# A change to a kernel

A Trainium2 kernel in raw Bass. Each change is traced through the code before it is run; then its result is given, and at the end why.

## The inputs

From the reference program:

~~~python
kernel_name = 'mk_adj_preln_d1_adj_r2_3eb7bd'
_drawn_inputs = setup_inputs
def setup_inputs(seed: int=0):
    np.random.seed(seed)
    _w = jnp.asarray
    def _rec_inputs():
        import jax
        import jax.numpy as jnp
        _gk = jax.random.key(seed)
        x = -0.0002928 + 1 * jax.random.normal(jax.random.fold_in(_gk, 1), (4096, 256), jnp.float32)
        _w = (1.0 + jnp.arange(4096, dtype=jnp.float32)) ** (-0.5)
        _w = _w / _w.mean()
        _pij = jnp.clip(0.000976562 * _w[:, None] * _w[None, :], 0.0, 1.0)
        _a = jax.random.uniform(jax.random.fold_in(_gk, 2), (4096, 4096)) < _pij
        adj = _a.astype(jnp.int32)
        return (x, adj)
    x, adj = _rec_inputs()
    def _L0_gnn_setup():
        import jax, jax.numpy as jnp
        import numpy as np
        N, D_IN, D_OUT = (4096, 256, 256)
        key = jax.random.key(seed)
        ks = jax.random.split(key, 8)
        scale_in = 1.0 / np.sqrt(D_IN)
        scale_cat = 1.0 / np.sqrt(2 * D_OUT)
        return {'x': jax.random.normal(ks[0], (N, D_IN), dtype=jnp.float32), 'adj': jax.random.randint(ks[1], (N, N), 0, 2, dtype=jnp.int32), 'W_self': jax.random.uniform(ks[2], (D_IN, D_OUT), jnp.float32, -scale_in, scale_in), 'b_self': jax.random.uniform(ks[3], (D_OUT,), jnp.float32, -scale_in, scale_in), 'W_nb': jax.random.uniform(ks[4], (D_IN, D_OUT), jnp.float32, -scale_in, scale_in), 'b_nb': jax.random.uniform(ks[5], (D_OUT,), jnp.float32, -scale_in, scale_in), 'W_comb': jax.random.uniform(ks[6], (2 * D_OUT, D_OUT), jnp.float32, -scale_cat, scale_cat), 'b_comb': jax.random.uniform(ks[7], (D_OUT,), jnp.float32, -scale_cat, scale_cat)}
    _L0_gnn_all = _L0_gnn_setup()
    _L0_gnn_in = {k: v for k, v in _L0_gnn_all.items() if k in ('W_self', 'b_self', 'W_nb', 'b_nb', 'W_comb', 'b_comb')}
    del _L0_gnn_all
    return {'x': x, 'adj': adj, 'L0_gnn_W_self': _L0_gnn_in['W_self'], 'L0_gnn_b_self': _L0_gnn_in['b_self'], 'L0_gnn_W_nb': _L0_gnn_in['W_nb'], 'L0_gnn_b_nb': _L0_gnn_in['b_nb'], 'L0_gnn_W_comb': _L0_gnn_in['W_comb'], 'L0_gnn_b_comb': _L0_gnn_in['b_comb']}
def setup_inputs(seed=0):
    import zlib
    import numpy as np
    out = dict(_drawn_inputs(seed))
    spreads = {}
    factors = {'L0_gnn_b_self': 5.977, 'L0_gnn_b_nb': 5.284, 'L0_gnn_b_comb': 3.14}
    for name, (base, spread) in spreads.items():
        noise = np.random.default_rng([zlib.crc32(name.encode()), seed]).standard_normal(out[name].shape)
        drawn = base * np.exp(spread * noise) if base else spread * noise
        out[name] = jnp.asarray(drawn.astype(out[name].dtype))
    for name, factor in factors.items():
        out[name] = (out[name] * factor).astype(out[name].dtype)
    return out
~~~

## The kernel

This version passes the check below. Parts that the changes do not touch are left out, as marked.

~~~python
from contextlib import ExitStack
import concourse.bass as bass
from concourse import mybir
ALU = mybir.AluOpType
ACT = mybir.ActivationFunctionType
F32 = mybir.dt.float32
F16 = mybir.dt.float16
I32 = mybir.dt.int32
P = 128
EPS = 1e-5
LIMIT = 1024.0
H_SCALE = 1024.0
MAGNITUDE = 0x7FFFFFFF
EXPONENT = 0x7F800000
INVERSE = 254 << 23
TINY = 1e-30
STEEP = 32.0
WARM_UP = 12
PAIRS = 16
GROUPS = 8
BLOCKS = 4
UNITS = BLOCKS * GROUPS
COLS = 512
RAWS = 4
RING = 3
A11, A12, A21, A22, S1, S4, S2, S3 = range(8)
T1, T2, T3, T4, B21, B22, B11, B12 = range(8)
P1, P6, P7, P5, P2, P4, P3 = range(7)
PRODUCTS = ((P1, A11, B11), (P6, S2, T2), (P7, S3, T3), (P5, S1, T1), (P2, A12, B21), (P4, A22, T4), (P3, S4, B22))
BOTTOM_FIRST = ((1, 0), (1, 1), (0, 0), (0, 1))
def gnn_kernel(nc, x_nat, x_t, adj_t, w_self_t, w_nb_t, w_comb, b_hidden, b_comb, out):
    D = 256
    KC = D // P
    rd_dram = nc.dram_tensor("rd_dram", (BLOCKS, 2, COLS), F32, kind="Internal").ap()
    with ExitStack() as ctx:
        def sb(name, shape, dt):
            return ctx.enter_context(nc.sbuf_tensor(name, shape, dt))
        def psum(name):
            return ctx.enter_context(nc.psum_tensor(name, [P, COLS], F32))
        def sem(name):
            return ctx.enter_context(nc.semaphore(name))
        xs = sb("xs", [P, GROUPS, 1024], F32)
        ops = sb("ops", [P, 7, PAIRS, 2, P], F16)
        ops_b12 = sb("ops_b12", [P, 2, 2, 2, P], F16)
        raw = sb("raw", [P, RAWS, 4 * COLS], I32)
        mask = sb("mask", [P, RING, 8, 2 * COLS], F16)
        parts = sb("parts", [P, 2, 8, 2, P], F32)
        h_t = sb("h_t", [P, 2, 2, 2, 2, 2, P], F16)
        counts = sb("counts", [P, 2, COLS], F16)
        counts_pair = sb("counts_pair", [P, 2, COLS], F16)
        ws_split = sb("ws_split", [P, 2, KC, D], F16)
        wn = sb("wn", [P, KC, D], F32)
# ... lines 53 to 70 left out
        ones_column = sb("ones_column", [P, 1], F16)
# ... lines 72 to 77 left out
        stage = mask[:, RING - 1, :, :].rearrange("p s n -> p (s n)").bitcast(F32)
# ... lines 79 to 86 left out
        late = parts[:, :, :, :, :].rearrange("p r o s n -> p (r o s n)")
        x_out = late[:, 0:2048].rearrange("p (h e n) -> p h e n", h=2, e=2)
        comb_1 = late[:, 2048:2560]
        comb_2 = late[:, 2560:3072]
        comb_3 = late[:, 3072:3584]
        comb_4 = late[:, 3584:4096]
        chunks = ((comb_1, comb_3), (comb_2, comb_4))
        rdeg_wide = h_t[:, 0].rearrange("p d e s q n -> p (d e s q n)").bitcast(F32).rearrange("p (e n) -> p e n", e=2)
        bank = [psum(f"bank{i}") for i in range(7)]
        misc = psum("misc")
        def nb_bank(b, k):
            return misc if b < BLOCKS - 1 or k == 0 else bank[(P1, P6, P7)[k - 1]]
        ps_wn, ps_ws, ps_colsum, ps_cols = (bank[P7], bank[P5]), (bank[P2], bank[P4]), bank[P3], misc
# ... lines 100 to 104 left out
        ht_landed = [sem(f"ht_landed{i}") for i in range(2)]
        xt_landed = sem("xt_landed")
# ... lines 107 to 116 left out
        wn_ready = sem("wn_ready")
        abs_ready = sem("abs_ready")
        colsum_ready = sem("colsum_ready")
        share_ready = sem("share_ready")
# ... lines 121 to 138 left out
        h_ready = sem("h_ready")
        t1_ready = sem("t1_ready")
        t2_ready = sem("t2_ready")
        t_ready = sem("t_ready")
        high_ready = sem("high_ready")
        low_ready = sem("low_ready")
        converted = sem("converted")
        s1_ready = sem("s1_ready")
        s2_ready = sem("s2_ready")
        s3_ready = sem("s3_ready")
        s4_ready = sem("s4_ready")
        pair_counted = sem("pair_counted")
        counted = sem("counted")
        unit_done = sem("unit_done")
# ... lines 153 to 155 left out
        product_done = [sem(f"product_done{i}") for i in range(6)]
# ... lines 157 to 159 left out
        p1_ready = sem("p1_ready")
        u2_ready = sem("u2_ready")
        u3_ready = sem("u3_ready")
        u4_ready = sem("u4_ready")
        c22_ready = sem("c22_ready")
        c11_ready = sem("c11_ready")
        c21_ready = sem("c21_ready")
        c12_ready = sem("c12_ready")
        scaled_ready = sem("scaled_ready")
# ... lines 169 to 173 left out
        def _(sp):
            def load_x(g):
                sp.dma_start(xs[:, g, :], x_nat[g]).then_inc(x_landed[g], 16)
            def load_raw(step):
                if step >= RAWS:
                    sp.wait_ge(converted, step - RAWS + 1)
                sp.dma_start(raw[:, step % RAWS, :], adj_t[step]).then_inc(raw_landed[step % RAWS], 16)
            wc_dram = w_comb.rearrange("(c p) n -> p c n", p=P)
            load_x(0)
            sp.dma_start(wn_t, w_nb_t.rearrange("(c p) n -> p c n", p=P)).then_inc(wn_landed, 16)
            sp.dma_start(wc[:, KC:2 * KC, :], wc_dram[:, KC:2 * KC, :]).then_inc(wn_landed, 16)
            load_x(1)
            sp.dma_start(ws_t, w_self_t.rearrange("(c p) n -> p c n", p=P)).then_inc(ws_landed, 16)
            sp.dma_start(wc[:, 0:KC, :], wc_dram[:, 0:KC, :]).then_inc(ws_landed, 16)
            sp.dma_start(b_cols[:, :], b_hidden).then_inc(biases_landed, 16)
            sp.dma_start(b_comb_cols[:, :], b_comb).then_inc(biases_landed, 16)
            load_raw(0)
            load_raw(1)
            load_x(2)
            load_raw(2)
            load_x(3)
            load_raw(3)
            for g in range(4, GROUPS):
                load_x(g)
            for step in range(RAWS, 2 * UNITS):
                load_raw(step)
        @block.gpsimd
        def _(pool):
            def normaliser(g):
                pool.wait_ge(moments_ready, g + 1)
                m = moments[:, g]
                nc.gpsimd.tensor_tensor(mean_sum[:], m[:, :, 1], m[:, :, 4], ALU.add)
# ... lines 206 to 237 left out
            nc.gpsimd.memset(first[0:1, :], 1.0).then_inc(first_ready, 1)
            pool.wait_ge(first_ready, 1)
            for g in range(GROUPS):
                normaliser(g)
            pool.wait_ge(low_ready, GROUPS)
            pool.dma_start(x_out, x_t[0]).then_inc(xt_landed, 16)
            for b in range(BLOCKS):
                pool.wait_ge(rdeg_ready, b + 1)
                pool.dma_start(rd_dram[b].rearrange("e (p c) -> p e c", p=P),
                               rdeg[:, :].rearrange("p (e c) -> p e c", e=2)).then_inc(rd_stored, 16)
                if b == 0:
                    pool.wait_ge(self_done, GROUPS - 1)
                pool.wait_ge(rd_stored, 16 * (b + 1))
                pool.dma_start(rdeg_wide, rd_dram[b:b + 1].rearrange("b e n -> b (e n)").broadcast_to([P, 2 * COLS])
                               .rearrange("p (e n) -> p e n", e=2)).then_inc(rd_landed, 16)
                for k, (side, half) in enumerate(BOTTOM_FIRST):
                    pool.wait_ge(out_ready, 4 * b + k + 1)
                    pool.dma_start(out[b][:, half, side, :], x_out[:, half, side, :]).then_inc(stored, 16)
                pool.wait_ge(stored, 64 * (b + 1))
                if b < BLOCKS - 1:
                    pool.dma_start(x_out, x_t[b + 1]).then_inc(xt_landed, 16)
        @block.scalar
        def _(act):
            def normalise(g):
                act.wait_ge(shift_ready, g + 1)
                if g >= 2:
                    act.wait_ge(low_ready, g - 1)
                for s in range(2):
                    for side in range(2):
                        k = 2 * s + side
                        o = B21 if side else B11
                        last = nc.scalar.activation(
                            parts[:, g % 2, o:o + 2, s, :],
                            xs[:, g, k * D:(k + 1) * D].rearrange("p (h n) -> p h n", h=2), ACT.Relu,
                            bias=shift[:, g, k:k + 1], scale=rstd[:, g, k:k + 1])
                last.then_inc(h_ready, 1)
            def take_high(g):
                act.wait_ge(t_ready, g + 1)
                if g >= 2:
                    act.wait_ge(ht_landed[g % 2], 64 * (g // 2))
                nc.scalar.copy(ops[:, :, 2 * g:2 * g + 2, 0, :], parts[:, g % 2, 0:7, :, :])
                nc.scalar.copy(ops_b12[:, g % 2, :, 0, :], parts[:, g % 2, B12, :, :]).then_inc(high_ready, 1)
            def transpose_h(g):
                act.wait_ge(low_ready, g + 1)
                if g >= 2:
                    act.wait_ge(self_done, g - 1)
                for half, side, o in ((0, 0, B11), (1, 0, B12), (0, 1, B21), (1, 1, B22)):
                    source = ops_b12[:, g % 2] if o == B12 else ops[:, o, 2 * g:2 * g + 2, :, :]
                    act.dma_start_transpose(h_t[:, g % 2, half, side].rearrange("p s q n -> p (s q) n"),
                                            source.rearrange("p s q n -> p (s q n)")).then_inc(ht_landed[g % 2], 16)
            def convert(step):
                u, s = step // 2, step % 2
                act.wait_ge(raw_landed[step % RAWS], 16 * (step // RAWS + 1))
                if u >= RING:
                    act.wait_ge(unit_done, u - RING + 1)
                if u == RING - 1:
                    act.wait_ge(ws_ready, 1)
                    act.wait_ge(cols_ready, 2)
                nc.scalar.activation(mask[:, u % RING, A11:A22 + 1, s * COLS:(s + 1) * COLS],
                                     raw[:, step % RAWS, :].rearrange("p (q n) -> p q n", q=4), ACT.Sigmoid,
                                     bias=steep_bias[:], scale=2 * STEEP).then_inc(converted, 1)
            def take_self(g, half):
                act.wait_ge(self_done, g + 1) if half else act.wait_ge(self_half_done, g + 1)
                nc.scalar.activation(xs[:, g, half * COLS:(half + 1) * COLS], misc[:, :], ACT.Identity,
                                     bias=bias[:, half:half + 1], scale=unscale_cols[:, half:half + 1]
                                     ).then_inc(s_ready, 1)
            def take_p1(b):
                act.wait_ge(product_done[P1], b + 1)
                nc.scalar.copy(comb_1, bank[P1][:, :]).then_inc(p1_ready, 1)
            act.wait_ge(steep_ready, 1)
            nc.scalar.activation(unscale_cols[:, 0:1], steep_bias[:], ACT.Sigmoid)
            act.wait_ge(wn_folded, 1)
            for c in range(KC):
                last = nc.scalar.copy(wn[:, c, :], ps_wn[c][:, 0:D])
# ... lines 312 to 330 left out
            for u in range(GROUPS, UNITS):
# ... lines 332 to 334 left out
                if u % GROUPS == 1:
                    take_p1(u // GROUPS - 1)
# ... lines 337 to 341 left out
            take_p1(BLOCKS - 1)
        @block.vector
        def _(dve):
            def take_moments(g):
                dve.wait_ge(x_landed[g], 16)
                for k in range(4):
                    last = nc.vector.bn_stats(moments[:, g, k, :], xs[:, g, k * D:(k + 1) * D])
                last.then_inc(moments_ready, 1)
            def b_side(g):
                f = parts[:, g % 2]
                dve.wait_ge(h_ready, g + 1)
                nc.vector.tensor_tensor(f[:, T1], f[:, B12], f[:, B11], ALU.subtract).then_inc(t1_ready, 1)
                nc.vector.tensor_tensor(f[:, T3], f[:, B22], f[:, B12], ALU.subtract)
                dve.wait_ge(t1_ready, g + 1)
                nc.vector.tensor_tensor(f[:, T2], f[:, B22], f[:, T1], ALU.subtract).then_inc(t2_ready, 1)
                dve.wait_ge(t2_ready, g + 1)
                nc.vector.tensor_tensor(f[:, T4], f[:, B21], f[:, T2], ALU.subtract).then_inc(t_ready, 1)
            def take_low(g):
                dve.wait_ge(high_ready, g + 1)
                t = slice(2 * g, 2 * g + 2)
                nc.vector.tensor_tensor(ops[:, :, t, 1, :], parts[:, g % 2, 0:7, :, :], ops[:, :, t, 0, :], ALU.subtract)
                nc.vector.tensor_tensor(ops_b12[:, g % 2, :, 1, :], parts[:, g % 2, B12, :, :],
                                        ops_b12[:, g % 2, :, 0, :], ALU.subtract).then_inc(low_ready, 1)
            def a_side(u):
                m = mask[:, u % RING]
                dve.wait_ge(converted, 2 * u + 2)
                nc.vector.tensor_tensor(m[:, S1], m[:, A21], m[:, A22], ALU.add).then_inc(s1_ready, 1)
                nc.vector.tensor_tensor(m[:, S3], m[:, A11], m[:, A21], ALU.subtract).then_inc(s3_ready, 1)
                dve.wait_ge(s1_ready, u + 1)
                nc.vector.tensor_tensor(m[:, S2], m[:, S1], m[:, A11], ALU.subtract).then_inc(s2_ready, 1)
                dve.wait_ge(s2_ready, u + 1)
                nc.vector.tensor_tensor(m[:, S4], m[:, A12], m[:, S2], ALU.subtract).then_inc(s4_ready, 1)
                first_of_block = u % GROUPS == 0
                target = counts if first_of_block else counts_pair
                if first_of_block and u > 0:
                    dve.wait_ge(deg_summed, u // GROUPS)
                dve.wait_ge(s4_ready, u + 1)
                nc.vector.tensor_tensor(target[:, :, :], m[:, S1:S4 + 1, 0:COLS], m[:, S1:S4 + 1, COLS:2 * COLS],
                                        ALU.add).then_inc(pair_counted, 1)
                dve.wait_ge(pair_counted, u + 1)
                if not first_of_block:
                    nc.vector.tensor_tensor(counts[:, :, :], counts[:, :, :], counts_pair[:, :, :],
                                            ALU.add).then_inc(counted, 1)
            def degree(b):
                dve.wait_ge(deg_summed, b + 1)
                nc.vector.tensor_scalar(deg[:], misc[:, 0:8], 1.0, H_SCALE, ALU.max, ALU.mult).then_inc(deg_taken, 1)
                dve.wait_ge(deg_taken, b + 1)
                if b > 0:
                    dve.wait_ge(rd_stored, 16 * b)
                nc.vector.reciprocal(rdeg[:], deg[:]).then_inc(rdeg_ready, 1)
            def combine(b):
                def done(i):
                    dve.wait_ge(product_done[i], b + 1)
                dve.wait_ge(p1_ready, b + 1)
                done(P6)
                nc.vector.tensor_tensor(comb_3, bank[P6][:, :], comb_1, ALU.add).then_inc(u2_ready, 1)
                done(P7)
                dve.wait_ge(u2_ready, b + 1)
                nc.vector.tensor_tensor(comb_2, bank[P7][:, :], comb_3, ALU.add).then_inc(u3_ready, 1)
                done(P5)
                dve.wait_ge(u3_ready, b + 1)
                nc.vector.tensor_tensor(comb_4, bank[P5][:, :], comb_2, ALU.add).then_inc(c22_ready, 1)
                nc.vector.tensor_tensor(comb_3, bank[P5][:, :], comb_3, ALU.add).then_inc(u4_ready, 1)
                done(P2)
                nc.vector.tensor_tensor(comb_1, bank[P2][:, :], comb_1, ALU.add).then_inc(c11_ready, 1)
                done(P4)
                dve.wait_ge(c22_ready, b + 1)
                nc.vector.tensor_tensor(comb_2, bank[P4][:, :], comb_2, ALU.add).then_inc(c21_ready, 1)
                dve.wait_ge(unit_done, GROUPS * (b + 1))
                dve.wait_ge(u4_ready, b + 1)
                nc.vector.tensor_tensor(comb_3, bank[P3][:, :], comb_3, ALU.add).then_inc(c12_ready, 1)
            def scale(b):
                dve.wait_ge(rd_landed, 16 * (b + 1))
                dve.wait_ge(c22_ready, b + 1)
                nc.vector.tensor_tensor(comb_4, comb_4, rdeg_wide[:, 1, :], ALU.mult).then_inc(scaled_ready, 1)
                dve.wait_ge(c21_ready, b + 1)
                nc.vector.tensor_tensor(comb_2, comb_2, rdeg_wide[:, 1, :], ALU.mult).then_inc(scaled_ready, 1)
                dve.wait_ge(c11_ready, b + 1)
                nc.vector.tensor_tensor(comb_1, comb_1, rdeg_wide[:, 0, :], ALU.mult).then_inc(scaled_ready, 1)
                dve.wait_ge(c12_ready, b + 1)
                nc.vector.tensor_tensor(comb_3, comb_3, rdeg_wide[:, 0, :], ALU.mult).then_inc(scaled_ready, 1)
            def finish(b, k):
                side, half = BOTTOM_FIRST[k]
                own = xs[:, 2 * b:2 * b + 2, half * COLS + side * D:half * COLS + (side + 1) * D]
                target = x_out[:, half, side, :]
                dve.wait_ge(nb_done, 4 * b + k + 1)
                nc.vector.tensor_tensor(own, nb_bank(b, k)[:, :].rearrange("p (g n) -> p g n", g=2), own,
                                        ALU.add).then_inc(pre_ready, 1)
                dve.wait_ge(xt_landed, 16 * (b + 1))
                dve.wait_ge(pre_ready, 4 * b + k + 1)
                nc.vector.scalar_tensor_tensor(out=target.rearrange("p (g n) -> p g n", g=2), in0=own, scalar=0.0,
                                               in1=target.rearrange("p (g n) -> p g n", g=2),
                                               op0=ALU.max, op1=ALU.add).then_inc(out_ready, 1)
# ... lines 435 to 439 left out
            for c in range(KC):
                last = nc.vector.tensor_scalar(abs_ws[:, c, :].bitcast(I32), ps_ws[c][:, 0:D].bitcast(I32),
                                               MAGNITUDE, None, ALU.bitwise_and)
            last.then_inc(abs_ready, 1)
            b_side(0)
            dve.wait_ge(colsum_ready, 1)
            nc.vector.tensor_scalar(share, ps_colsum[:, 0:D], TINY, 1.0 / LIMIT,
                                    ALU.max, ALU.mult).then_inc(share_ready, 1)
            dve.wait_ge(share_ready, 1)
            nc.vector.tensor_scalar(unscale.bitcast(I32), share.bitcast(I32), EXPONENT, None,
                                    ALU.bitwise_and).then_inc(unscale_ready, 1)
# ... lines 451 to 461 left out
            nc.vector.tensor_scalar(unscale_cols[:, :], ps_cols[:, 2:4], 1.0 / H_SCALE, None,
                                    ALU.mult).then_inc(cols_ready, 1)
            dve.wait_ge(ws_high_ready, 1)
            nc.vector.tensor_tensor(ws_split[:, 1], ws_scaled, ws_split[:, 0], ALU.subtract).then_inc(ws_ready, 1)
            for u in range(GROUPS):
                if u + 1 < GROUPS:
                    b_side(u + 1)
                a_side(u)
# ... lines 470 to 473 left out
            for b in range(BLOCKS):
                if b < BLOCKS - 1:
                    a_side(GROUPS * (b + 1))
                degree(b)
                combine(b)
                if b < BLOCKS - 1:
                    a_side(GROUPS * (b + 1) + 1)
                scale(b)
                for k in range(4):
                    if b < BLOCKS - 1:
                        a_side(GROUPS * (b + 1) + 2 + k)
                    finish(b, k)
                if b < BLOCKS - 1:
                    a_side(GROUPS * (b + 1) + 6)
                    a_side(GROUPS * (b + 1) + 7)
        @block.tensor
        def _(pe):
            def fold(w_t, offset, target, c):
                for m in range(KC):
                    last = nc.tensor.matmul(target[c][:, 0:D], w_t[:, m, c * P:(c + 1) * P], wc[:, offset + m, :],
                                            start=(m == 0), stop=(m == KC - 1))
                return last
            def product(u, i):
                p, slot, o = PRODUCTS[i]
                b, g = u // GROUPS, u % GROUPS
                for s in range(2):
                    t = 2 * g + s
                    for part in range(2):
                        last = nc.tensor.matmul(bank[p][:, :], ops[:, o, t, part, :],
                                                mask[:, u % RING, slot, s * COLS:(s + 1) * COLS],
                                                start=(g == 0 and s == 0 and part == 0),
                                                stop=(g == GROUPS - 1 and s == 1 and part == 1))
                if p == P3:
                    last.then_inc(unit_done, 1)
                elif g == GROUPS - 1:
                    last.then_inc(product_done[p], 1)
            def self_half(g, half):
                for c in range(KC):
                    for part in range(2):
                        for w_part in range(2):
                            last = nc.tensor.matmul(
                                misc[:, :], ws_split[:, w_part, c, half * P:(half + 1) * P],
                                h_t[:, g % 2, c, :, :, part, :].rearrange("p e s n -> p (e s) n"),
                                start=(c == 0 and part == 0 and w_part == 0),
                                stop=(c == KC - 1 and part == 1 and w_part == 1))
                last.then_inc(self_done if half else self_half_done, 1)
            def degrees(b):
                pe.wait_ge(pair_counted, GROUPS * (b + 1))
                pe.wait_ge(counted, (GROUPS - 1) * (b + 1))
                for side in range(2):
                    for c in range(4):
                        target = misc[:, 4 * side + c:4 * side + c + 1]
                        last = nc.tensor.matmul(target, counts[:, 0, c::4], ones_column[:], start=True, stop=(side == 1))
                        if side == 0:
                            last = nc.tensor.matmul(target, counts[:, 1, c::4], ones_column[:], start=False, stop=True)
                last.then_inc(deg_summed, 1)
            def neighbours(b, k):
                side, half = BOTTOM_FIRST[k]
                for c in range(KC):
                    last = nc.tensor.matmul(nb_bank(b, k)[:, :], wn[:, c, half * P:(half + 1) * P], chunks[side][c],
                                            start=(c == 0), stop=(c == KC - 1))
                last.then_inc(nb_done, 1)
            pe.wait_ge(ones_ready, 1)
            for _ in range(WARM_UP):
# ... lines 538 to 557 left out
            for half in range(2):
                last = nc.tensor.matmul(ps_cols[:, 2 + half:3 + half], unscale[:, half * P:(half + 1) * P], first[:],
                                        start=True, stop=True)
            last.then_inc(cols_summed, 1)
            pe.wait_ge(column_ready, 1)
            for u in range(UNITS):
                b, g = u // GROUPS, u % GROUPS
                def begin(i, taken):
                    if b > 0 and g == 0:
                        pe.wait_ge(taken, b)
                    product(u, i)
                pe.wait_ge(converted, 2 * u + 2)
                if b == 0:
                    pe.wait_ge(low_ready, g + 1)
                begin(0, p1_ready)
                pe.wait_ge(s2_ready, u + 1)
                begin(1, u2_ready)
                if 1 <= u <= GROUPS:
                    pe.wait_ge(ht_landed[(u - 1) % 2], 64 * ((u - 1) // 2 + 1))
                    if u == 1:
                        pe.wait_ge(ws_ready, 1)
# ... lines 579 to 584 left out
                if u == 0:
                    pe.wait_ge(wn_ready, 1)
                pe.wait_ge(s3_ready, u + 1)
                begin(2, u3_ready)
                if b > 0 and 2 <= g <= 5:
                    k = g - 2
                    if k == 0:
                        pe.wait_ge(scaled_ready, 4 * b - 2)
                        if b == 1:
                            pe.wait_ge(s_ready, 2 * GROUPS)
# ... lines 595 to 598 left out
                    if k == 2:
                        pe.wait_ge(scaled_ready, 4 * b)
                    neighbours(b - 1, k)
                pe.wait_ge(s1_ready, u + 1)
                begin(3, u4_ready)
                if u == 0:
                    pe.wait_ge(ws_scaled_ready, 1)
                begin(4, c11_ready)
# ... lines 607 to 609 left out
                begin(5, c21_ready)
                pe.wait_ge(s4_ready, u + 1)
                if u == 0:
                    pe.wait_ge(share_ready, 1)
# ... lines 614 to 619 left out
                if b > 0 and g == 0:
                    pe.wait_ge(c12_ready, b)
                product(u, 6)
            for k in range(4):
                pe.wait_ge(scaled_ready, 4 * BLOCKS - (2 if k < 2 else 0))
                neighbours(BLOCKS - 1, k)
def kernel(x, adj, L0_gnn_W_self, L0_gnn_b_self, L0_gnn_W_nb, L0_gnn_b_nb, L0_gnn_W_comb, L0_gnn_b_comb):
# ... lines 627 to 630 left out
    N, D = x.shape
    KC = D // P
    x_nat = x.reshape(2, GROUPS, 2, P, D).transpose(1, 3, 2, 0, 4).reshape(GROUPS, P, 4 * D)
    x_t = x.reshape(2, BLOCKS, COLS, KC, P).transpose(1, 4, 3, 0, 2)
# ... lines 635 to 648 left out
    ins = [nc.dram_tensor(name, a.shape, mybir.dt.from_np(a.dtype), kind="ExternalInput").ap()
           for name, a in arrays.items()]
    out = nc.dram_tensor("out", (BLOCKS, P, KC, 2, COLS), F32, kind="ExternalOutput").ap()
# ... lines 652 to 655 left out
~~~

## The check

Each version is built for the chip and then run in the instruction-level simulator with its race detector on. The run must end, and the outputs must be finite and agree with the reference within bounds. A version can fail by a data race, a semaphore race, a deadlock, NaN or inf, wrong values, a read of memory that it has not written, or a refusal by the build. The simulator fills memory that was never written with NaN and refuses most reads of bytes that still belong to an earlier tile. The race detector takes semaphore waits and drains, with what follows from them, as order. Queue order serves between TensorE's matmuls and transposes, except in the row-tile case below; on another engine it does not order a compute instruction's write after an earlier compute instruction's read, whatever the distance. It also counts as data races, when nothing orders them, two engines on one PSUM bank and 32-partition quadrant, reads included; two matmuls from different row tiles of one tiling mode into one bank and quadrant; and two Pool instructions in which different Q7 cores both read or both write the same 16 partitions, the cores being counted from each operand's start partition. A wait on an engine's compute instruction covers its earlier compute instructions. Most reads of SBUF or PSUM bytes last written under another tensor's name are refused, padding included.

## Change 1, to the kernel above

~~~diff
--- before.py
+++ after.py
@@ -21,13 +21,11 @@
 BLOCKS = 4
 UNITS = BLOCKS * GROUPS
 COLS = 512
-RAWS = 4
-RING = 3
-A11, A12, A21, A22, S1, S4, S2, S3 = range(8)
-T1, T2, T3, T4, B21, B22, B11, B12 = range(8)
-P1, P6, P7, P5, P2, P4, P3 = range(7)
-PRODUCTS = ((P1, A11, B11), (P6, S2, T2), (P7, S3, T3), (P5, S1, T1), (P2, A12, B21), (P4, A22, T4), (P3, S4, B22))
-BOTTOM_FIRST = ((1, 0), (1, 1), (0, 0), (0, 1))
+RAWS = 6
+RING = 4
+A11, A12, A21, A22 = range(4)
+QUARTERS = ((1, 0), (1, 1), (0, 0), (0, 1))
+BANKS = 7
 def gnn_kernel(nc, x_nat, x_t, adj_t, w_self_t, w_nb_t, w_comb, b_hidden, b_comb, out):
     D = 256
     KC = D // P
@@ -40,12 +38,14 @@
         def sem(name):
             return ctx.enter_context(nc.semaphore(name))
         xs = sb("xs", [P, GROUPS, 1024], F32)
-        ops = sb("ops", [P, 7, PAIRS, 2, P], F16)
-        ops_b12 = sb("ops_b12", [P, 2, 2, 2, P], F16)
+        ops = sb("ops", [P, 2, 2, PAIRS, 2, P], F16)
         raw = sb("raw", [P, RAWS, 4 * COLS], I32)
-        mask = sb("mask", [P, RING, 8, 2 * COLS], F16)
-        parts = sb("parts", [P, 2, 8, 2, P], F32)
+        mask = sb("mask", [P, RING, 4, 2 * COLS], F16)
+        parts = sb("parts", [P, 2, 2, 2, 2, P], F32)
+        x_out = sb("x_out", [P, 2, 2, COLS], F32)
+        scaled = sb("scaled", [P, 4, COLS], F32)
         h_t = sb("h_t", [P, 2, 2, 2, 2, 2, P], F16)
+        sides = sb("sides", [P, 2, 2 * COLS], F16)
         counts = sb("counts", [P, 2, COLS], F16)
         counts_pair = sb("counts_pair", [P, 2, COLS], F16)
         ws_split = sb("ws_split", [P, 2, KC, D], F16)
@@ -75,7 +75,7 @@
         unscale_cols = sb("unscale_cols", [P, KC], F32)
         deg = sb("deg", [P, 8], F32)
         rdeg = sb("rdeg", [P, 8], F32)
-        stage = mask[:, RING - 1, :, :].rearrange("p s n -> p (s n)").bitcast(F32)
+        stage = mask[:, 1:RING, :, :].rearrange("p r s n -> p (r s n)").bitcast(F32)
         ws_t = stage[:, 0:512].rearrange("p (c n) -> p c n", c=KC)
         wn_t = stage[:, 512:1024].rearrange("p (c n) -> p c n", c=KC)
         wc = stage[:, 1024:2048].rearrange("p (c n) -> p c n", c=2 * KC)
@@ -84,19 +84,14 @@
         share = stage[:, 3072:3328]
         unscale = stage[:, 3328:3584]
         rescale = stage[:, 3584:3840]
-        late = parts[:, :, :, :, :].rearrange("p r o s n -> p (r o s n)")
-        x_out = late[:, 0:2048].rearrange("p (h e n) -> p h e n", h=2, e=2)
-        comb_1 = late[:, 2048:2560]
-        comb_2 = late[:, 2560:3072]
-        comb_3 = late[:, 3072:3584]
-        comb_4 = late[:, 3584:4096]
-        chunks = ((comb_1, comb_3), (comb_2, comb_4))
         rdeg_wide = h_t[:, 0].rearrange("p d e s q n -> p (d e s q n)").bitcast(F32).rearrange("p (e n) -> p e n", e=2)
-        bank = [psum(f"bank{i}") for i in range(7)]
+        bank = [psum(f"bank{i}") for i in range(BANKS)]
         misc = psum("misc")
+        def sum_bank(b, k):
+            return bank[(4 * b + k) % BANKS]
         def nb_bank(b, k):
-            return misc if b < BLOCKS - 1 or k == 0 else bank[(P1, P6, P7)[k - 1]]
-        ps_wn, ps_ws, ps_colsum, ps_cols = (bank[P7], bank[P5]), (bank[P2], bank[P4]), bank[P3], misc
+            return misc if b < BLOCKS - 1 or k == 0 else bank[k + 1]
+        ps_wn, ps_ws, ps_colsum, ps_cols = (bank[2], bank[3]), (bank[4], bank[5]), bank[6], misc
         x_landed = [sem(f"x_landed{g}") for g in range(GROUPS)]
         wn_landed = sem("wn_landed")
         ws_landed = sem("ws_landed")
@@ -137,34 +132,20 @@
         rstd_ready = sem("rstd_ready")
         shift_ready = sem("shift_ready")
         h_ready = sem("h_ready")
-        t1_ready = sem("t1_ready")
-        t2_ready = sem("t2_ready")
-        t_ready = sem("t_ready")
         high_ready = sem("high_ready")
         low_ready = sem("low_ready")
         converted = sem("converted")
-        s1_ready = sem("s1_ready")
-        s2_ready = sem("s2_ready")
-        s3_ready = sem("s3_ready")
-        s4_ready = sem("s4_ready")
+        sides_counted = sem("sides_counted")
         pair_counted = sem("pair_counted")
         counted = sem("counted")
         unit_done = sem("unit_done")
         self_done = sem("self_done")
         self_half_done = sem("self_half_done")
         s_ready = sem("s_ready")
-        product_done = [sem(f"product_done{i}") for i in range(6)]
+        block_done = [sem(f"block_done{i}") for i in range(3)]
         deg_summed = sem("deg_summed")
         deg_taken = sem("deg_taken")
         rdeg_ready = sem("rdeg_ready")
-        p1_ready = sem("p1_ready")
-        u2_ready = sem("u2_ready")
-        u3_ready = sem("u3_ready")
-        u4_ready = sem("u4_ready")
-        c22_ready = sem("c22_ready")
-        c11_ready = sem("c11_ready")
-        c21_ready = sem("c21_ready")
-        c12_ready = sem("c12_ready")
         scaled_ready = sem("scaled_ready")
         nb_done = sem("nb_done")
         pre_ready = sem("pre_ready")
@@ -195,7 +176,7 @@
             load_raw(3)
             for g in range(4, GROUPS):
                 load_x(g)
-            for step in range(RAWS, 2 * UNITS):
+            for step in range(4, 2 * UNITS):
                 load_raw(step)
         @block.gpsimd
         def _(pool):
@@ -240,7 +221,7 @@
             for g in range(GROUPS):
                 normaliser(g)
             pool.wait_ge(low_ready, GROUPS)
-            pool.dma_start(x_out, x_t[0]).then_inc(xt_landed, 16)
+            pool.dma_start(x_out[:, :, :, :], x_t[0]).then_inc(xt_landed, 16)
             for b in range(BLOCKS):
                 pool.wait_ge(rdeg_ready, b + 1)
                 pool.dma_start(rd_dram[b].rearrange("e (p c) -> p e c", p=P),
@@ -250,12 +231,12 @@
                 pool.wait_ge(rd_stored, 16 * (b + 1))
                 pool.dma_start(rdeg_wide, rd_dram[b:b + 1].rearrange("b e n -> b (e n)").broadcast_to([P, 2 * COLS])
                                .rearrange("p (e n) -> p e n", e=2)).then_inc(rd_landed, 16)
-                for k, (side, half) in enumerate(BOTTOM_FIRST):
+                for k, (side, half) in enumerate(QUARTERS):
                     pool.wait_ge(out_ready, 4 * b + k + 1)
                     pool.dma_start(out[b][:, half, side, :], x_out[:, half, side, :]).then_inc(stored, 16)
                 pool.wait_ge(stored, 64 * (b + 1))
                 if b < BLOCKS - 1:
-                    pool.dma_start(x_out, x_t[b + 1]).then_inc(xt_landed, 16)
+                    pool.dma_start(x_out[:, :, :, :], x_t[b + 1]).then_inc(xt_landed, 16)
         @block.scalar
         def _(act):
             def normalise(g):
@@ -265,32 +246,31 @@
                 for s in range(2):
                     for side in range(2):
                         k = 2 * s + side
-                        o = B21 if side else B11
                         last = nc.scalar.activation(
-                            parts[:, g % 2, o:o + 2, s, :],
+                            parts[:, g % 2, side, :, s, :],
                             xs[:, g, k * D:(k + 1) * D].rearrange("p (h n) -> p h n", h=2), ACT.Relu,
                             bias=shift[:, g, k:k + 1], scale=rstd[:, g, k:k + 1])
                 last.then_inc(h_ready, 1)
             def take_high(g):
-                act.wait_ge(t_ready, g + 1)
-                if g >= 2:
-                    act.wait_ge(ht_landed[g % 2], 64 * (g // 2))
-                nc.scalar.copy(ops[:, :, 2 * g:2 * g + 2, 0, :], parts[:, g % 2, 0:7, :, :])
-                nc.scalar.copy(ops_b12[:, g % 2, :, 0, :], parts[:, g % 2, B12, :, :]).then_inc(high_ready, 1)
+                act.wait_ge(h_ready, g + 1)
+                for side in range(2):
+                    last = nc.scalar.copy(ops[:, side, :, 2 * g:2 * g + 2, 0, :], parts[:, g % 2, side])
+                last.then_inc(high_ready, 1)
             def transpose_h(g):
                 act.wait_ge(low_ready, g + 1)
                 if g >= 2:
                     act.wait_ge(self_done, g - 1)
-                for half, side, o in ((0, 0, B11), (1, 0, B12), (0, 1, B21), (1, 1, B22)):
-                    source = ops_b12[:, g % 2] if o == B12 else ops[:, o, 2 * g:2 * g + 2, :, :]
-                    act.dma_start_transpose(h_t[:, g % 2, half, side].rearrange("p s q n -> p (s q) n"),
-                                            source.rearrange("p s q n -> p (s q n)")).then_inc(ht_landed[g % 2], 16)
+                for side in range(2):
+                    for half in range(2):
+                        act.dma_start_transpose(h_t[:, g % 2, half, side].rearrange("p s q n -> p (s q) n"),
+                                                ops[:, side, half, 2 * g:2 * g + 2].rearrange("p s q n -> p (s q n)")
+                                                ).then_inc(ht_landed[g % 2], 16)
             def convert(step):
                 u, s = step // 2, step % 2
                 act.wait_ge(raw_landed[step % RAWS], 16 * (step // RAWS + 1))
                 if u >= RING:
                     act.wait_ge(unit_done, u - RING + 1)
-                if u == RING - 1:
+                if u == 1:
                     act.wait_ge(ws_ready, 1)
                     act.wait_ge(cols_ready, 2)
                 nc.scalar.activation(mask[:, u % RING, A11:A22 + 1, s * COLS:(s + 1) * COLS],
@@ -301,9 +281,6 @@
                 nc.scalar.activation(xs[:, g, half * COLS:(half + 1) * COLS], misc[:, :], ACT.Identity,
                                      bias=bias[:, half:half + 1], scale=unscale_cols[:, half:half + 1]
                                      ).then_inc(s_ready, 1)
-            def take_p1(b):
-                act.wait_ge(product_done[P1], b + 1)
-                nc.scalar.copy(comb_1, bank[P1][:, :]).then_inc(p1_ready, 1)
             act.wait_ge(steep_ready, 1)
             nc.scalar.activation(unscale_cols[:, 0:1], steep_bias[:], ACT.Sigmoid)
             act.wait_ge(wn_folded, 1)
@@ -332,14 +309,11 @@
                 convert(2 * u)
                 if u == GROUPS:
                     take_self(u - 2, 0)
-                if u % GROUPS == 1:
-                    take_p1(u // GROUPS - 1)
                 if u == GROUPS + 1:
                     take_self(u - 2, 0)
                 convert(2 * u + 1)
                 if u < GROUPS + 2:
                     take_self(u - 2, 1)
-            take_p1(BLOCKS - 1)
         @block.vector
         def _(dve):
             def take_moments(g):
@@ -347,36 +321,23 @@
                 for k in range(4):
                     last = nc.vector.bn_stats(moments[:, g, k, :], xs[:, g, k * D:(k + 1) * D])
                 last.then_inc(moments_ready, 1)
-            def b_side(g):
-                f = parts[:, g % 2]
-                dve.wait_ge(h_ready, g + 1)
-                nc.vector.tensor_tensor(f[:, T1], f[:, B12], f[:, B11], ALU.subtract).then_inc(t1_ready, 1)
-                nc.vector.tensor_tensor(f[:, T3], f[:, B22], f[:, B12], ALU.subtract)
-                dve.wait_ge(t1_ready, g + 1)
-                nc.vector.tensor_tensor(f[:, T2], f[:, B22], f[:, T1], ALU.subtract).then_inc(t2_ready, 1)
-                dve.wait_ge(t2_ready, g + 1)
-                nc.vector.tensor_tensor(f[:, T4], f[:, B21], f[:, T2], ALU.subtract).then_inc(t_ready, 1)
             def take_low(g):
                 dve.wait_ge(high_ready, g + 1)
-                t = slice(2 * g, 2 * g + 2)
-                nc.vector.tensor_tensor(ops[:, :, t, 1, :], parts[:, g % 2, 0:7, :, :], ops[:, :, t, 0, :], ALU.subtract)
-                nc.vector.tensor_tensor(ops_b12[:, g % 2, :, 1, :], parts[:, g % 2, B12, :, :],
-                                        ops_b12[:, g % 2, :, 0, :], ALU.subtract).then_inc(low_ready, 1)
-            def a_side(u):
-                m = mask[:, u % RING]
+                for side in range(2):
+                    target = ops[:, side, :, 2 * g:2 * g + 2, :, :]
+                    last = nc.vector.tensor_tensor(target[:, :, :, 1, :], parts[:, g % 2, side], target[:, :, :, 0, :],
+                                                   ALU.subtract)
+                last.then_inc(low_ready, 1)
+            def count(u):
+                m = mask[:, u % RING].rearrange("p (e q) n -> p e q n", e=2)
                 dve.wait_ge(converted, 2 * u + 2)
-                nc.vector.tensor_tensor(m[:, S1], m[:, A21], m[:, A22], ALU.add).then_inc(s1_ready, 1)
-                nc.vector.tensor_tensor(m[:, S3], m[:, A11], m[:, A21], ALU.subtract).then_inc(s3_ready, 1)
-                dve.wait_ge(s1_ready, u + 1)
-                nc.vector.tensor_tensor(m[:, S2], m[:, S1], m[:, A11], ALU.subtract).then_inc(s2_ready, 1)
-                dve.wait_ge(s2_ready, u + 1)
-                nc.vector.tensor_tensor(m[:, S4], m[:, A12], m[:, S2], ALU.subtract).then_inc(s4_ready, 1)
+                nc.vector.tensor_tensor(sides[:, :, :], m[:, :, 0, :], m[:, :, 1, :], ALU.add).then_inc(sides_counted, 1)
                 first_of_block = u % GROUPS == 0
                 target = counts if first_of_block else counts_pair
                 if first_of_block and u > 0:
                     dve.wait_ge(deg_summed, u // GROUPS)
-                dve.wait_ge(s4_ready, u + 1)
-                nc.vector.tensor_tensor(target[:, :, :], m[:, S1:S4 + 1, 0:COLS], m[:, S1:S4 + 1, COLS:2 * COLS],
+                dve.wait_ge(sides_counted, u + 1)
+                nc.vector.tensor_tensor(target[:, :, :], sides[:, :, 0:COLS], sides[:, :, COLS:2 * COLS],
                                         ALU.add).then_inc(pair_counted, 1)
                 dve.wait_ge(pair_counted, u + 1)
                 if not first_of_block:
@@ -389,39 +350,17 @@
                 if b > 0:
                     dve.wait_ge(rd_stored, 16 * b)
                 nc.vector.reciprocal(rdeg[:], deg[:]).then_inc(rdeg_ready, 1)
-            def combine(b):
-                def done(i):
-                    dve.wait_ge(product_done[i], b + 1)
-                dve.wait_ge(p1_ready, b + 1)
-                done(P6)
-                nc.vector.tensor_tensor(comb_3, bank[P6][:, :], comb_1, ALU.add).then_inc(u2_ready, 1)
-                done(P7)
-                dve.wait_ge(u2_ready, b + 1)
-                nc.vector.tensor_tensor(comb_2, bank[P7][:, :], comb_3, ALU.add).then_inc(u3_ready, 1)
-                done(P5)
-                dve.wait_ge(u3_ready, b + 1)
-                nc.vector.tensor_tensor(comb_4, bank[P5][:, :], comb_2, ALU.add).then_inc(c22_ready, 1)
-                nc.vector.tensor_tensor(comb_3, bank[P5][:, :], comb_3, ALU.add).then_inc(u4_ready, 1)
-                done(P2)
-                nc.vector.tensor_tensor(comb_1, bank[P2][:, :], comb_1, ALU.add).then_inc(c11_ready, 1)
-                done(P4)
-                dve.wait_ge(c22_ready, b + 1)
-                nc.vector.tensor_tensor(comb_2, bank[P4][:, :], comb_2, ALU.add).then_inc(c21_ready, 1)
-                dve.wait_ge(unit_done, GROUPS * (b + 1))
-                dve.wait_ge(u4_ready, b + 1)
-                nc.vector.tensor_tensor(comb_3, bank[P3][:, :], comb_3, ALU.add).then_inc(c12_ready, 1)
             def scale(b):
                 dve.wait_ge(rd_landed, 16 * (b + 1))
-                dve.wait_ge(c22_ready, b + 1)
-                nc.vector.tensor_tensor(comb_4, comb_4, rdeg_wide[:, 1, :], ALU.mult).then_inc(scaled_ready, 1)
-                dve.wait_ge(c21_ready, b + 1)
-                nc.vector.tensor_tensor(comb_2, comb_2, rdeg_wide[:, 1, :], ALU.mult).then_inc(scaled_ready, 1)
-                dve.wait_ge(c11_ready, b + 1)
-                nc.vector.tensor_tensor(comb_1, comb_1, rdeg_wide[:, 0, :], ALU.mult).then_inc(scaled_ready, 1)
-                dve.wait_ge(c12_ready, b + 1)
-                nc.vector.tensor_tensor(comb_3, comb_3, rdeg_wide[:, 0, :], ALU.mult).then_inc(scaled_ready, 1)
+                for k, (side, half) in enumerate(QUARTERS):
+                    if k < 3:
+                        dve.wait_ge(block_done[k], b + 1)
+                    else:
+                        dve.wait_ge(unit_done, GROUPS * (b + 1))
+                    nc.vector.tensor_tensor(scaled[:, k, :], sum_bank(b, k)[:, :], rdeg_wide[:, side, :],
+                                            ALU.mult).then_inc(scaled_ready, 1)
             def finish(b, k):
-                side, half = BOTTOM_FIRST[k]
+                side, half = QUARTERS[k]
                 own = xs[:, 2 * b:2 * b + 2, half * COLS + side * D:half * COLS + (side + 1) * D]
                 target = x_out[:, half, side, :]
                 dve.wait_ge(nb_done, 4 * b + k + 1)
@@ -441,7 +380,6 @@
                 last = nc.vector.tensor_scalar(abs_ws[:, c, :].bitcast(I32), ps_ws[c][:, 0:D].bitcast(I32),
                                                MAGNITUDE, None, ALU.bitwise_and)
             last.then_inc(abs_ready, 1)
-            b_side(0)
             dve.wait_ge(colsum_ready, 1)
             nc.vector.tensor_scalar(share, ps_colsum[:, 0:D], TINY, 1.0 / LIMIT,
                                     ALU.max, ALU.mult).then_inc(share_ready, 1)
@@ -464,28 +402,24 @@
             dve.wait_ge(ws_high_ready, 1)
             nc.vector.tensor_tensor(ws_split[:, 1], ws_scaled, ws_split[:, 0], ALU.subtract).then_inc(ws_ready, 1)
             for u in range(GROUPS):
-                if u + 1 < GROUPS:
-                    b_side(u + 1)
-                a_side(u)
+                count(u)
                 if u + 1 < GROUPS:
                     take_low(u + 1)
                 if u + 3 < GROUPS:
                     take_moments(u + 3)
             for b in range(BLOCKS):
+                degree(b)
+                scale(b)
                 if b < BLOCKS - 1:
-                    a_side(GROUPS * (b + 1))
-                degree(b)
-                combine(b)
-                if b < BLOCKS - 1:
-                    a_side(GROUPS * (b + 1) + 1)
-                scale(b)
+                    count(GROUPS * (b + 1))
+                    count(GROUPS * (b + 1) + 1)
                 for k in range(4):
                     if b < BLOCKS - 1:
-                        a_side(GROUPS * (b + 1) + 2 + k)
+                        count(GROUPS * (b + 1) + 2 + k)
                     finish(b, k)
                 if b < BLOCKS - 1:
-                    a_side(GROUPS * (b + 1) + 6)
-                    a_side(GROUPS * (b + 1) + 7)
+                    count(GROUPS * (b + 1) + 6)
+                    count(GROUPS * (b + 1) + 7)
         @block.tensor
         def _(pe):
             def fold(w_t, offset, target, c):
@@ -493,20 +427,26 @@
                     last = nc.tensor.matmul(target[c][:, 0:D], w_t[:, m, c * P:(c + 1) * P], wc[:, offset + m, :],
                                             start=(m == 0), stop=(m == KC - 1))
                 return last
-            def product(u, i):
-                p, slot, o = PRODUCTS[i]
+            def product(u, k):
+                side, half = QUARTERS[k]
                 b, g = u // GROUPS, u % GROUPS
+                if k == 0:
+                    pe.wait_ge(converted, 2 * u + 2)
+                    if b == 0:
+                        pe.wait_ge(low_ready, g + 1)
+                if g == 0 and 4 * b + k >= BANKS:
+                    pe.wait_ge(scaled_ready, 4 * b + k - BANKS + 1)
                 for s in range(2):
-                    t = 2 * g + s
-                    for part in range(2):
-                        last = nc.tensor.matmul(bank[p][:, :], ops[:, o, t, part, :],
-                                                mask[:, u % RING, slot, s * COLS:(s + 1) * COLS],
-                                                start=(g == 0 and s == 0 and part == 0),
-                                                stop=(g == GROUPS - 1 and s == 1 and part == 1))
-                if p == P3:
+                    for j in range(2):
+                        for part in range(2):
+                            last = nc.tensor.matmul(sum_bank(b, k)[:, :], ops[:, j, half, 2 * g + s, part, :],
+                                                    mask[:, u % RING, 2 * side + j, s * COLS:(s + 1) * COLS],
+                                                    start=(g == 0 and s == 0 and j == 0 and part == 0),
+                                                    stop=(g == GROUPS - 1 and s == 1 and j == 1 and part == 1))
+                if k == 3:
                     last.then_inc(unit_done, 1)
                 elif g == GROUPS - 1:
-                    last.then_inc(product_done[p], 1)
+                    last.then_inc(block_done[k], 1)
             def self_half(g, half):
                 for c in range(KC):
                     for part in range(2):
@@ -523,14 +463,12 @@
                 for side in range(2):
                     for c in range(4):
                         target = misc[:, 4 * side + c:4 * side + c + 1]
-                        last = nc.tensor.matmul(target, counts[:, 0, c::4], ones_column[:], start=True, stop=(side == 1))
-                        if side == 0:
-                            last = nc.tensor.matmul(target, counts[:, 1, c::4], ones_column[:], start=False, stop=True)
+                        last = nc.tensor.matmul(target, counts[:, side, c::4], ones_column[:], start=True, stop=True)
                 last.then_inc(deg_summed, 1)
             def neighbours(b, k):
-                side, half = BOTTOM_FIRST[k]
+                side, half = QUARTERS[k]
                 for c in range(KC):
-                    last = nc.tensor.matmul(nb_bank(b, k)[:, :], wn[:, c, half * P:(half + 1) * P], chunks[side][c],
+                    last = nc.tensor.matmul(nb_bank(b, k)[:, :], wn[:, c, half * P:(half + 1) * P], scaled[:, (0 if side else 2) + c, :],
                                             start=(c == 0), stop=(c == KC - 1))
                 last.then_inc(nb_done, 1)
             pe.wait_ge(ones_ready, 1)
@@ -562,16 +500,7 @@
             pe.wait_ge(column_ready, 1)
             for u in range(UNITS):
                 b, g = u // GROUPS, u % GROUPS
-                def begin(i, taken):
-                    if b > 0 and g == 0:
-                        pe.wait_ge(taken, b)
-                    product(u, i)
-                pe.wait_ge(converted, 2 * u + 2)
-                if b == 0:
-                    pe.wait_ge(low_ready, g + 1)
-                begin(0, p1_ready)
-                pe.wait_ge(s2_ready, u + 1)
-                begin(1, u2_ready)
+                product(u, 0)
                 if 1 <= u <= GROUPS:
                     pe.wait_ge(ht_landed[(u - 1) % 2], 64 * ((u - 1) // 2 + 1))
                     if u == 1:
@@ -582,10 +511,7 @@
                     if u == GROUPS:
                         pe.wait_ge(deg_taken, 1)
                     self_half(u - 1, 0)
-                if u == 0:
-                    pe.wait_ge(wn_ready, 1)
-                pe.wait_ge(s3_ready, u + 1)
-                begin(2, u3_ready)
+                product(u, 1)
                 if b > 0 and 2 <= g <= 5:
                     k = g - 2
                     if k == 0:
@@ -599,27 +525,22 @@
                     if k == 2:
                         pe.wait_ge(scaled_ready, 4 * b)
                     neighbours(b - 1, k)
-                pe.wait_ge(s1_ready, u + 1)
-                begin(3, u4_ready)
                 if u == 0:
+                    pe.wait_ge(wn_ready, 1)
                     pe.wait_ge(ws_scaled_ready, 1)
-                begin(4, c11_ready)
+                product(u, 2)
                 if 1 <= u <= GROUPS:
                     pe.wait_ge(s_ready, 2 * u - 1)
                     self_half(u - 1, 1)
-                begin(5, c21_ready)
-                pe.wait_ge(s4_ready, u + 1)
-                if u == 0:
-                    pe.wait_ge(share_ready, 1)
                 if g == GROUPS - 1:
                     if b == 0:
                         pe.wait_ge(s_ready, 2 * u)
                     else:
                         pe.wait_ge(pre_ready, 4 * b)
                     degrees(b)
-                if b > 0 and g == 0:
-                    pe.wait_ge(c12_ready, b)
-                product(u, 6)
+                if u == 0:
+                    pe.wait_ge(share_ready, 1)
+                product(u, 3)
             for k in range(4):
                 pe.wait_ge(scaled_ready, 4 * BLOCKS - (2 if k < 2 else 0))
                 neighbours(BLOCKS - 1, k)
~~~

### Trace

1. Hunks in order, no judgement.
- Constants: `RAWS` 4→6, `RING` 3→4. The Strassen slot tables go, and `QUARTERS` and `BANKS = 7` arrive.
- Buffers: `ops` [P,2,2,16,2,P], `mask` with 4 planes per slot, smaller `parts`. `x_out`, `scaled` and `sides` are new, and `ops_b12` goes.
- `stage` now covers mask slots 1..3. The `late` overlay goes, `sum_bank` arrives, and `nb_bank` is remapped.
- Semaphores: `t*_ready`, `s1..s4_ready`, `p1/u/c*_ready` and `product_done` go. `sides_counted` and `block_done[3]` arrive.
- SP: the raw loop starts at 4. Pool: `x_out` is its own tensor.
- ACT: new `take_high` and `transpose_h`, the `convert` setup wait moves to u == 1, `take_p1` goes.
- DVE: `b_side` goes, `a_side` becomes `count`, `combine` folds into `scale`, and the block loop is reordered.
- PE: `product` becomes four quarters of 8 matmuls, `degrees` loses its correction, and the waits on `s1..s4_ready` go.

2. Space per partition. ops 57344→32768, ops_b12 −2048, raw 32768→49152, mask 49152→32768, parts 16384→8192, and x_out 8192 + scaled 8192 + sides 4096 are added. The net is −14336 bytes, so it fits if the former did.

3. Does `stage` still fit, and is it protected? It has 3·4·1024 fp16 = 6144 fp32, and the highest printed slice ends at 3840. Slot 0 lies outside it, so unit 0 may convert early. Unit 1 waits `ws_ready` and `cols_ready` 2, and units 2 and 3 follow on ACT. Whether ACT issues its high copy of W_self before `convert(2)` lies in left-out lines of the ACT program, so that stays undecided.

4. Setup banks against products. Block 0 uses banks 0,1,2,3. Banks 2 and 3 hold `ps_wn`, and PE waits `wn_ready` before `product(0, 2)`. Banks 4 and 5 (`ps_ws`) and 6 (`ps_colsum`) are first used in block 1, after `ws_scaled_ready` and `share_ready`. Closed.

5. Bank rotation. Index 4b+k reuses index 4b+k−7, whose reader is scale number 4b+k−6. The wait is `scaled_ready, 4 * b + k - BANKS + 1`, the same number. At b=1, k=3 the index is 7, bank 0, wait 1. At b=3 the indices 12..15 take banks 5,6,0,1. The last neighbours use banks 2,3,4, whose sums were read by scale(2), at most 12, and PE waits 14 or 16. Closed.

6. `scaled` indexing. Quarters 0,1 are side 1 halves 0,1, and quarters 2,3 are side 0. `(0 if side else 2) + c` matches. PE waits 4b−2 for the first pair and 4b for the second. Overwriting by scale(b) follows DVE's own waits on `nb_done` up to 4b in `finish(b-1, 3)`. Closed.

7. Values. Output side = sum over j of mask plane 2·side+j times ops side j. With A11,A12,A21,A22 = 0..3 that is the plain block product. `sides` adds planes 0+1 and 2+3, and the second add joins s=0 and s=1, so `degrees` with one matmul per side is right.

8. DVE's own buffers. `sides` is read by the pair add, and `pair_counted` is waited before the next unit rewrites it. The next write of `counts_pair` waits `sides_counted` for an instruction later than the `counted` add, which covers that add. Closed.

9. Deadlock around blocks. At u=7 `degrees(0)` waits `s_ready` 14. ACT reaches take_self(6,1) after converts 16 and 17, which need `unit_done` 5, available. At u=8 PE waits `deg_taken` 1, then `s_ready` 15, and for `product(8,3)` `scaled_ready` 1. scale(0) needs `block_done` values and `unit_done` 8 already coming from unit 7, plus `rd_landed`, which needs `self_done` 7, met by u=7. No cycle in printed lines.

10. Raw ring. `load_raw(4)` and `load_raw(5)` go to untouched slots. Step 6 waits `converted` 1, and ACT waits 16·(step//6+1). Closed.

11. Mask ring: who releases a slot? `convert` for unit u writes planes 0..3 of slot u%4 after `act.wait_ge(unit_done, u - RING + 1)`. That is PE's last quarter of unit u−4. The slot has a second reader, DVE: `count` reads `m[:, :, 0, :]` and `m[:, :, 1, :]`. Does `unit_done` imply that read? Formerly PE waited `s2_ready`, `s3_ready`, `s1_ready` and `s4_ready` before its last product, so `unit_done` carried all DVE reads of A11..A22. Those waits are gone. `sides_counted` is waited only by DVE, and `pair_counted` by DVE and by `degrees` at g == 7.

12. Could another chain close it? Take u=12, slot 0: `convert(24)` waits `raw_landed` and `unit_done` 9. Unit 8 on PE waits `converted` 18, `deg_taken` 1, the `ht_landed` and `s_ready` values, and `scaled_ready` 1. DVE's order is degree(0), scale(0) ×4, then count(8). The newest DVE increment that PE needs is the first scale, before count(8). SP's load of step 24 waits `converted` 19, an ACT count. The diff context and the original together print the whole ACT loop for u ≥ 8, namely two converts and the take_self calls, the last at u=9, and none waits on count(8). So count(8)'s read and the write by `convert(24)` are unordered.

13. Other trips. Unit 9 has no DVE wait at all, so `convert(26)` against count(9) is open too. Unit 10 waits `scaled_ready` 2, also before count(10). For units 0..3, PE's `low_ready` waits and ACT's transposes may order some, but part of those ACT lines is left out. The last conversions, u=28..31, reuse the slots of units 24..27. Unit 24's newest printed DVE wait is `scaled_ready` 12−7+3+1 = 9, in scale(2), again before count(24).

14. Weighing. Every other rotation closes. The freed mask slot ignores its DVE reader, and the missing order holds on every schedule, so the race detector should report ACT's write against DVE's read. Wrong degrees would be only a possible consequence. A hang from the earlier `ws_ready` wait depends on unseen lines and ranks below. The forecast is a data race on `mask`.

Verdict before the run: it fails with a data race (chance of passing: 4 in 100).

### Result

The version failed with a data race.

~~~text
RaceCondition: Single-core race (core 0)
WRITE(mask) without proper synchronization with prior op READ(mask) which is DVE instruction #90, but this WRITE is only synchronized with DVE instructions through #86.
Prior Instruction I-1002 : DVE TensorTensor wait:S[converted]>=18 out=[dt.float16@sides_set:[[2048, 128], [1, 2048]]] in=[dt.float16@mask_set:[[16384, 128], [2048, 2], [1, 1024]], dt.float16@mask_set+1024:[[16384, 128], [2048, 2], [1, 1024]]] op=AluOpType.add  update:S[sides_counted]++1
Current Instruction I-738 : ACT Activation wait:S[unit_done]>=9 out=[dt.float16@mask_set:[[16384, 128], [1024, 4], [1, 512]]] in=[dt.int32@raw_set:[[12288, 128], [1, 2048]], dt.float32@steep_bias_set:[[1, 128], [1, 1]], 64, 0] func=ActivationFunctionType.Sigmoid  update:S[converted]++1
~~~

## Trying a fix

Steps 11 and 12 found this. The write is `convert(24)` on `unit_done` 9; the prior read is `count(8)`, DVE #90, waiting `converted` 18. Coverage ends at #86, the first of `scale(0)`'s four multiplies (#86 to #89). The repair must make `convert` await DVE's read; `sides_counted` already marks it.

~~~diff
--- before.py
+++ after.py
@@ -271,4 +271,5 @@
                 if u >= RING:
                     act.wait_ge(unit_done, u - RING + 1)
+                    act.wait_ge(sides_counted, u - RING + 1)
                 if u == 1:
                     act.wait_ge(ws_ready, 1)
~~~

After `sides_counted` reaches u−3, the reads of unit u−4 in that mask slot are finished, so every later rotation is closed. The new risk is a cycle: `convert(24)` now needs `count(8)`, which follows `scale(0)`; that needs PE's units through 7, ACT's converts 16 and 17 and the degree transfer. Later, `count(8*b+7)` follows `finish(b-1, 3)`, whose neighbour product belongs to PE unit 8b+5, before unit 8b+11 converts. Left-out lines or a later hidden race remain the main doubt. Chance of passing: 88 in 100.

The patched version passed the check.

The run confirms that the race is gone and that no hang or second fault shows in the simulator; the patched version was not run on a chip.

The line cures the fault. `sides_counted` u−3 marks the read of unit u−4, so it asks for no more order than the slot needs. It gives up ACT's freedom to refill a slot before DVE has counted it, and keeps the rest of the change.

## Why change 1 failed

A ring slot is free only when all its readers have finished. The rule rests on the Trainium skill's architecture overview: engines run independently, and unsynchronised access to shared memory is a real hazard.

Before the change, PE's waits on `s1_ready` to `s4_ready` let `unit_done` carry DVE's reads of the planes that `convert` rewrites.

A late DVE could count neighbours from a later unit's mask and spoil the degrees on a chip (not run).

The trace in hindsight. The forecast of a data race on `mask` was right, and by the true cause. Steps 11 and 12 decided it: one names the removed waits, the other the pair of units and the missing chain.

Recounted, these hold: the net of −14336 bytes, `stage` of 6144 fp32, `scaled_ready` 1 at index 7 and 9 in unit 24, and `converted` 19 for the load of step 24.

Step 3 left a doubt on left-out ACT lines, and step 9's freedom from a cycle covered printed lines only. The patched version passed with the left-out lines unchanged, so no hang or stage fault shows in the simulator. Step 13's open pair at unit 9 is closed by the same added wait.

To carry over. When a change drops waits by which one engine followed another's reads, list every reader of each ring slot and check that the waits of the slot's next writer, with what follows from them, still cover each read. Here TensorE's `unit_done` no longer covered VectorE's counting read.
